# A change to a kernel

A Trainium2 kernel in raw Bass. Each change is traced through the code before it is run; then its result is given, and at the end why.

## The inputs

The reference program's inputs, by name, type and shape:

~~~text
x: float32 [16, 128, 1024]
ctx_1024: float32 [16, 128, 256]
L0_xattn_Wq: float32 [128, 128]
L0_xattn_Wk: float32 [128, 128]
L0_xattn_Wv: float32 [128, 128]
L0_xattn_Wskip: float32 [128, 128]
L0_ffn_gate_Wq: int32 [2752, 512]
L0_ffn_up_Wq: int32 [2752, 512]
L0_ffn_down_Wq: int32 [1024, 1376]
L0_ffn_gate_scale: float32 [2752, 16]
L0_ffn_gate_zero: float32 [2752, 16]
L0_ffn_up_scale: float32 [2752, 16]
L0_ffn_up_zero: float32 [2752, 16]
L0_ffn_down_scale: float32 [1024, 43]
L0_ffn_down_zero: float32 [1024, 43]
~~~

## The kernel

This version passes the check below. Parts that the changes do not touch are left out, as marked.

~~~python
from contextlib import ExitStack
import numpy as np
import concourse.bass as bass
from concourse import mybir
F32 = mybir.dt.float32
F16 = mybir.dt.float16
BF16 = mybir.dt.bfloat16
I32 = mybir.dt.int32
ALU = mybir.AluOpType
ACT = mybir.ActivationFunctionType
X_AXIS = mybir.AxisListType.X
P = 128
B, C, N = 16, 128, 1024
M = 256
# ... lines 15 to 19 left out
H = N // 2
TOK = B * C
J = N // 256
# ... lines 23 to 27 left out
NOUT = 512
W11, W12, W22, S2, S3, S4, S1 = range(7)
X11, X21, X22, T1, T2, T3, T4 = range(7)
X12 = 7
NOP = 7
# ... lines 33 to 36 left out
GT = TOK // GROUPS
# ... lines 38 to 41 left out
def block_of_step(i, which):
    k = (i - 3) // 2
    block = {"between": (k - 1, X21) if i % 2 else (k, X22), "after": (k, X12) if i % 2 else (k, X11)}[which]
    return block if block[0] >= 0 else None
STEPS = B + 1
LAST = B // 2 - 1
XNS2 = 4
LATE = [(LAST, X12), (LAST, X22), (LAST, X11), (LAST, X21)]
NTH_LATE = {u: n for n, u in enumerate(LATE)}
NTH_SPLIT = {u: n for n, u in enumerate(LATE[1:])}
SUMS = [T3, T1, T2, T4]
def nth_sum(k, u):
    return 4 * k + SUMS.index(u)
def first_sum_of_step(i):
    k = (i - 5) // 2
    return [(k, T1 if i % 2 else T4)] if k >= 0 else []
def second_sum_of_step(i):
    k = (i - 5) // 2 if i % 2 else (i - 4) // 2
    return [(k, T2 if i % 2 else T3)] if k >= 0 else []
def turned_in_step(i):
    blocks = [block_of_step(i, w) for w in ("between", "after")]
    between, after = ([u] if u and u[1] != X12 else [] for u in blocks)
    return between + first_sum_of_step(i), after, second_sum_of_step(i)
TURNED = [u for i in range(STEPS) for part in turned_in_step(i) for u in part]
NTH_TURNED = {u: n for n, u in enumerate(TURNED)}
TURNED_LATE = [(LAST - 1, X21), (LAST - 1, T1), (LAST - 1, T2), (LAST - 1, T4)]
NTH_BLOCK = {u: n for n, u in enumerate(u for u in TURNED + TURNED_LATE if u[1] in (X11, X21, X22))}
# ... lines 69 to 72 left out
def uses_of_step(i):
# ... lines 74 to 76 left out
    if i + 1 < B:
        uses += [("keys", i + 1)]
# ... lines 79 to 82 left out
USES = [("keys", 0)] + [use for i in range(STEPS) for use in uses_of_step(i)]
NTH_USE = {use: n for n, use in enumerate(USES)}
XNS = 3
LATER = 2
def build(nc, x, ctx_in, att_weights, packed, grids, scales, zeros, out):
    ctx = ExitStack()
    with ctx:
        def sb(name, shape, dt):
            return ctx.enter_context(nc.sbuf_tensor(name, shape, dt))
        def sem(name):
            return ctx.enter_context(nc.semaphore(name))
        xt = sb("xt", [P, NOP, 2, J, GT], F16)
# ... lines 95 to 98 left out
        quant = sb("quant", [P, JW], I32)
        grid = sb("grid", [P, 2, JW], F32)
        temps = sb("temps", [P, 4, 2, 512], F32)
        park = sb("park", [P, 7168], F32)
        more = sb("more", [P, NOUT], F32)
        stage = sb("stage", [P, STAGES, N], F32)
        places = [stage[:, 0, NOUT:N], stage[:, 1, NOUT:N], more[:, :]]
        part12 = [[places[(g + k) % 3] for k in range(QUADS)] for g in range(2)]
        m1s, u2, s3h, s1h = (temps[:, k // 2, k % 2, :] for k in range(4))
        y_kept = [s3h, s1h]
        act_h, u1 = temps[:, 2, :, :], temps[:, 3, :, :]
        h_hi = park[:, 0:1792].bitcast(F16).rearrange("p (k t) -> p k t", k=7)
        h_lo = park[:, 1792:3584].bitcast(BF16).rearrange("p (k t) -> p k t", k=7)
        w_d = park[:, 3584:7168].bitcast(F16).rearrange("p (a k o) -> p a k o", a=2, k=7)
        hx_hi = w_gu1[:, 0, W22:W22 + 4, :].rearrange("p k t -> p (k t)")
        hx_lo = w_gu1[:, 1, W22:W22 + 4, :].rearrange("p k t -> p (k t)").bitcast(BF16)
        hy_hi = park[:, 0:1024].bitcast(F16)
        hy_lo = park[:, 1792:2816].bitcast(BF16)
        w_last = park[:, 3584:5632].bitcast(F16).rearrange("p (a e o) -> p a e o", a=2, e=2)
        grids_all = w_gu0[:, :, :, :].rearrange("p a o n -> p (a o n)")[:, 0:12 * 344].bitcast(F32).rearrange(
            "p (k n) -> p k n", k=6)
        prob = temps[:, 0:2, :, :].rearrange("p a b n -> p (a b n)").rearrange("p (t m) -> p t m", t=NT)
        xn = [park[:, N * k:N * k + N] for k in range(3)]
        xn2 = park[:, 3072:7168].rearrange("p (s n) -> p s n", s=XNS2)
        x12 = more[:, :].rearrange("p (c r) -> p c r", c=8)
        def row_part(k, u):
            rows = xn2[:, (2 * k + int(u in (X12, X22))) % XNS2, :]
            return rows[:, H:N] if u in (X21, X22) else rows[:, 0:H]
        last_columns = xt[:, :, :, :, :].rearrange("p u a j t -> p u (a j) t").bitcast(F32)[:, :, :, (GT - P) // 2:]
        def mixed(k, u):
            if k < LAST:
                return last_columns[:, u, :, :]
            return stage[:, 1:3, :].rearrange("p s (h c r) -> p (s h) c r", h=2, c=8)[:, u - T1, :, :]
        def xt_of(k, u, part):
            return xt[:, u, part, :, P * k:P * k + P]
        slots_late = [park[:, 1024 + 512 * n:1536 + 512 * n].bitcast(F16).rearrange("p (a j r) -> p a j r", a=2, j=J)
                      for n in range(4)]
        def staged(k, u, part):
            if (k, u) in TURNED_LATE:
                return slots_late[TURNED_LATE.index((k, u))][:, part, :, :]
            return slots[NTH_TURNED[k, u] % SLOTS][:, part, :, :]
        def low_high(k, u, part):
            return staged(k, u, part) if k < LAST else xt_of(k, u, part)
        spare = w_gu1[:, :, :, :].rearrange("p a o n -> p (a o n)").bitcast(F32)
# ... lines 143 to 152 stand in the diff
            "p (s n) -> p s n", n=N)
        def acc(t):
            return spare_acc[:, t, :] if t < B - STAGES else stage[:, t % STAGES, :]
        def row(b):
            return stage[:, b % XROWS, :] if b % XROWS < STAGES else spare[:, 0:1024]
        pow2 = sb("pow2", [P, 16], F32)
        pow2_tmp = sb("pow2_tmp", [P, 8], F32)
        ident = sb("ident", [P, P], F32)
        stats = sb("stats", [P, 2, 2, 6], F32)
        mv = sb("mv", [P, 2, 2, 2], F32)
        var_eps = sb("var_eps", [P, 2], F32)
        rstd = sb("rstd", [P, 2, 2], F32)
        carrier = sb("carrier", [P, 1], F32)
        eps = sb("eps", [P, 1], F32)
        neg_half = sb("neg_half", [P, 1], F32)
        neg_max = sb("neg_max", [P, 2, NTH], F32)
        total = sb("total", [P, 2, NTH], F32)
        inv_total = sb("inv_total", [P, 2, NTH], F32)
        ps = ctx.enter_context(nc.psum_tensor("ps", [P, 8, 512], F32))
        ps_e = [ps[:, 2 * f:2 * f + 2, :].rearrange("p b (t m) -> p (b t) m", m=M) for f in range(2)]
        ps_o = ps[:, 6, :]
        ps_m = ps[:, 7, :]
        def ring_bank(use):
            return ps[:, RING[NTH_USE[use] % 3], :] if use in NTH_USE else ps_m
        s_weights_in = sem("s_weights_in")
        s_more_weights_in = sem("s_more_weights_in")
        s_grids_in = sem("s_grids_in")
        s_first_x_in = [sem("s_first_x_in0"), sem("s_first_x_in1")]
        s_x_in = [sem("s_x_in0"), sem("s_x_in1")]
        s_ctx_in = [sem("s_ctx_in0"), sem("s_ctx_in1")]
        s_raw_in = sem("s_raw_in")
        s_grid_in = sem("s_grid_in")
        s_store = [sem(f"s_store{n}") for n in range(XROWS)]
        s_add11 = [sem("s_add11_0"), sem("s_add11_1")]
        s_add12 = [[sem(f"s_add12_{g}_{n}") for n in range(QUADS)] for g in range(2)]
        s_add2 = [sem("s_add2_0"), sem("s_add2_1")]
        s_acc_in = [sem(f"s_acc_in{n}") for n in range(B)]
        s_out = sem("s_out")
        s_out_end = sem("s_out_end")
        s_last = sem("s_last")
        s_const = sem("s_const")
        s_extreme = sem("s_extreme")
        s_extreme_all = sem("s_extreme_all")
        s_pow2 = sem("s_pow2")
        s_qk = sem("s_qk")
# ... lines 198 to 204 stand in the diff
        s_rstd = [sem("s_rstd1"), sem("s_rstd2")]
        s_xn = sem("s_xn")
        s_xn2 = sem("s_xn2")
        s_mixed = sem("s_mixed")
        s_first_energy = sem("s_first_energy")
        s_first_max = sem("s_first_max")
        s_energy = sem("s_energy")
        s_max = sem("s_max")
        s_exp = sem("s_exp")
        s_inv = sem("s_inv")
        s_prob = sem("s_prob")
        s_prob_t = sem("s_prob_t")
        s_prob_t_sb = sem("s_prob_t_sb")
        s_att = sem("s_att")
        s_res = sem("s_res")
        s_block_hi = sem("s_block_hi")
        s_block_lo = sem("s_block_lo")
        s_turned = [sem(f"s_turned{n}") for n in range(SLOTS)]
        s_turned_late = [sem(f"s_turned_late{n}") for n in range(4)]
        s_xt_ps = sem("s_xt_ps")
        s_xt_hi = sem("s_xt_hi")
        s_xt_lo = sem("s_xt_lo")
        s_x12 = sem("s_x12")
        s_sum_hi = sem("s_sum_hi")
        s_sum_lo = sem("s_sum_lo")
        s_nibble = sem("s_nibble")
# ... lines 231 to 288 left out
        def _(sp):
            def load_batch(i):
                k, par = i // 2, i % 2
                if i >= 2:
                    if i > 2:
                        sp.wait_ge(s_x_in[par], 16 * k - 16 * (par == 0))
                    wait(sp, s_kv, i - 1)
                if i >= XROWS:
                    sp.wait_ge(s_xn2, i - XROWS + 1)
                    sp.wait_ge(s_store[i % XROWS], 16 * (i // XROWS))
                b = batch_of(i)
                if i == 0:
                    for h in range(2):
                        cols = slice(H * h, H * h + H)
                        sp.dma_start(row(0)[:, cols], x[b, :, cols]).then_inc(s_first_x_in[h], 16)
                sp.dma_start(ctx_sb[:, par, :], ctx_in[b, :, :]).then_inc(s_ctx_in[par], 16)
                if i:
                    sp.dma_start(row(i), x[b, :, :]).then_inc(s_x_in[par], 16)
            def store_batch(i):
                sp.wait_ge(s_res, 2 * i + 2)
                sp.dma_start(out[batch_of(i), :, :], row(i)).then_inc(s_store[i % XROWS], 16)
            def load_grid(job, done):
                wait(sp, s_weight, done)
                for g in range(QG):
                    rows = slice(g * P // QG, (g + 1) * P // QG)
                    sp.dma_start(grid[rows, :, :], grids[job, g:g + 1, :, :].to_broadcast([P // QG, 2, JW])
                                 ).then_inc(s_grid_in, 16)
            def load_raw(job, done):
                wait(sp, s_weight_lo, done)
                sp.dma_start(raw[:, :], packed[job, :, :]).then_inc(s_raw_in, 16)
            def turn(units):
                for k, u in units:
                    late = (k, u) in TURNED_LATE
                    done = s_turned_late[TURNED_LATE.index((k, u))] if late else s_turned[NTH_TURNED[k, u] % SLOTS]
                    if u in (X11, X21, X22):
                        sp.wait_ge(s_block_lo, NTH_BLOCK[k, u] + 1)
# ... lines 325 to 330 stand in the diff
                    sp.dma_start(xt[:, u, :, :, P * k:P * k + P].rearrange("p a j t -> p (a j) t"),
                                 src.rearrange("p a j r -> p (a j) r"), transpose=True).then_inc(done, 16)
            def turn_begin(i):
                turn(turned_in_step(i)[0][:1])
            def turn_end(i):
                turn(turned_in_step(i - 1)[2])
                turn(first_sum_of_step(i))
                turn(turned_in_step(i)[1])
            for i in range(B):
                if i >= 4:
                    turn_begin(i - 3)
                load_batch(i)
                if i == 2:
                    for k in range(3):
                        sp.dma_start(grids_all[:, k, :], scales[k, :, :]).then_inc(s_grids_in, 16)
                        sp.dma_start(grids_all[:, 3 + k, :], zeros[k, :, :]).then_inc(s_grids_in, 16)
                if i == 4:
                    load_raw(0, 0)
                    load_grid(0, 0)
                if i >= 4:
                    turn_end(i - 3)
                    store_batch(i - 4)
            for i in range(B - 3, STEPS):
                turn_begin(i)
                if i == B - 1:
                    load_raw(1, 4)
                turn_end(i)
# ... lines 358 to 364 left out
            with sp.Fori(3, 3 * PAIRS + 2, 1) as j:
# ... lines 366 to 369 left out
            sp.wait_ge(s_nibble, 6 * PAIRS + 5)
            load_raw(3 * PAIRS + 3, 0)
            load_grid(3 * PAIRS + 3, 6 * PAIRS + 5)
            def adds_done():
                for s in s_add11 + s_add2:
                    sp.wait_ge(s, 16 * QUADS * PAIRS)
                for s in s_add12[0] + s_add12[1]:
                    sp.wait_ge(s, 16 * PAIRS)
            sp.wait_ge(s_p3, 4 * PAIRS + 2)
            adds_done()
            for t in range(B):
                sp.dma_start(acc(t), out[t, :, :]).then_inc(s_acc_in[t], 16)
            for t in range(B - 1):
                sp.wait_ge(s_last, 2 * t + 2)
                sp.dma_start(out[t, :, :], acc(t)).then_inc(s_out, 16)
            for n, o in enumerate((slice(0, 512), slice(512, 768))):
                sp.wait_ge(s_last, 2 * (B - 1) + n + 1)
                sp.dma_start(out[B - 1, :, o], acc(B - 1)[:, o]).then_inc(s_out, 16)
            sp.wait_ge(s_out, 16 * (B + 1))
            for n in range(XROWS):
                sp.wait_ge(s_store[n], 16 * len(range(n, B, XROWS)))
        @block.gpsimd
        def _(pool):
# ... lines 393 to 399 left out
            def inverse_deviation(which, b):
                count[0] += 1
                par = b % 2
                wait(pool, s_rstd[which], b)
                pool.wait_ge(s_mv[which], b + 1)
                pool.tensor_tensor(var_eps[:, which:which + 1], mv[:, which, par, 1:2], eps[:, :],
                                   ALU.add).then_inc(s_eps, 1)
                pool.wait_ge(s_eps, count[0])
                pool.tensor_tensor(rstd[:, which, par:par + 1], var_eps[:, which:which + 1],
                                   neg_half[:, :], ALU.pow).then_inc(s_rstd[which], 1)
            def sum_lo(k, u):
                n = nth_sum(k, u)
                pool.wait_ge(s_sum_hi, n + 1)
                pool.tensor_tensor(low_high(k, u, 1).rearrange("p j (h r) -> p j h r", h=2),
                                   mixed(k, u).rearrange("p (j h) r -> p j h r", h=2),
                                   low_high(k, u, 0).rearrange("p j (h r) -> p j h r", h=2), ALU.subtract
                                   ).then_inc(s_sum_lo, 1)
# ... lines 417 to 422 left out
            for i in range(1, STEPS):
                k = (i - 5) // 2
                if k >= 0:
                    pool.wait_ge(s_inv, min(2 * i + 1, 2 * B))
                    sum_lo(k, T3 if i % 2 else T2)
                    sum_lo(k, T1 if i % 2 else T4)
# ... lines 429 to 431 left out
            for u in SUMS:
                sum_lo(LAST - 1, u)
            for u in SUMS:
                sum_lo(LAST, u)
# ... lines 436 to 453 left out
                if at % 2:
                    if k < QUADS:
                        add11(QUADS * group + k)
                elif k >= 1:
                    add2(QUADS * group + k - 1)
                    add12(QUADS * group + k - 1)
            def fourth_block(group):
                pool.wait_ge(s_h1, 2 * group + 2)
                wait(pool, s_h_lo, 7 * (group - 1) + S1H + 1)
                pool.tensor_tensor(s1h, u1[:, 0, :], u1[:, 1, :], ALU.add).then_inc(s_h_sum1, 1)
            for n in range(XROWS):
                pool.wait_ge(s_store[n], 16 * len(range(n, B, XROWS)))
            for group in range(2 * PAIRS):
                if group:
                    fourth_block(group)
                for at in range(1, 11):
                    adds(group, at)
        @block.tensor
        def _(pe):
            def bank_free(use):
                n = NTH_USE[use] - len(RING)
                if n >= 0:
                    use_over(n)
            def use_over(n):
                kind, *of = USES[n]
                if kind == "probs":
# ... lines 480 to 486 stand in the diff
                pe.wait_ge(s_ctx_in[par], 16 * (b // 2) + 16)
                bank_free(("keys", b))
                pe.matmul(bank[:, 0:M], qk_t, ctx_sb[:, par, :], start=True, stop=True)
                for h in range(2):
                    mm = pe.matmul(bank[:, M + C * h:M + C * h + C], ctx_sb[:, par, P * h:P * h + P],
                                   w_att[:, 2, :], start=True, stop=True)
                mm.then_inc(s_kv, 1)
            def probs_transposed(b, f):
                pe.wait_ge(s_prob, 2 * b + f + 1)
                for h in range(2):
                    bank_free(("probs", b, f, h))
                    bank = ring_bank(("probs", b, f, h))
                    for t in range(NTH):
                        mm = pe.transpose(bank[:, P * t:P * t + P],
# ... lines 501 to 514 stand in the diff
            def block_transposed(unit):
                k, u = unit
                second = u in (X12, X22)
                pe.wait_ge(s_xn2, 2 * k + 1 + int(second))
                if u == X12:
                    use_over(max(n for n in range(len(USES)) if n % 3 == 2))
                elif u == X22:
                    pe.wait_ge(s_x12, 1)
                else:
                    pe.wait_ge(s_xt_lo, NTH_SPLIT[unit])
                bank = ps_m
                for j in range(J):
                    mm = pe.transpose(bank[:, P * j:P * j + P], row_part(k, u)[:, P * j:P * j + P], ident[:, :])
                mm.then_inc(s_xt_ps, 1)
# ... lines 529 to 539 stand in the diff
                pe.matmul(ps_o[:, 0:P], ident[:, :], ident[:, :], start=True, stop=True)
            pe.wait_ge(s_weights_in, 16)
            pe.matmul(ps_m[:, 0:C], w_att[:, 1, :], w_att[:, 0, :], start=True, stop=True).then_inc(s_qk, 1)
            pe.wait_ge(s_qk_sb, 1)
            pe.wait_ge(s_more_weights_in, 16)
            keys_values(0)
            for i in range(4):
                if i != 1:
                    energies(i, 0)
                if i >= 1:
                    values(i - 1, 0)
                energies(i, 1)
                if i >= 1:
                    probs_transposed(i - 1, 1)
                keys_values(i + 1)
                if i == 0:
                    energies(1, 0)
                if i >= 1:
                    values(i - 1, 1)
                probs_transposed(i, 0)
            for i in range(4, B):
                energies(i, 0)
                values(i - 1, 0)
                energies(i, 1)
                probs_transposed(i - 1, 1)
                if i + 1 < B:
                    keys_values(i + 1)
                values(i - 1, 1)
                probs_transposed(i, 0)
            def product(e, g, w, xb, bank, fresh):
                cols = slice(512 * g, 512 * g + 512)
                n = 0
                for j in range(J):
                    for wp, xp in ((0, 0), (0, 1), (1, 0)):
                        mm = pe.matmul(bank, w_gu[e][:, wp, w, P * j:P * j + P], xt[:, xb, xp, j, cols],
                                       start=(fresh and n == 0), stop=(n == 3 * J - 1), skip_group_check=not fresh)
                        n += 1
                return mm
            def instance(n, e, g, lo, after):
# ... lines 579 to 587 left out
                product(e, g, S2, T2, b, True).then_inc(s_p6, 1)
# ... lines 589 to 598 left out
                product(e, g, S1, T1, c, True).then_inc(s_p5, 1)
                after(4)
                pe.wait_ge(s_u2, n + 1)
                product(e, g, W22, T4, b, False).then_inc(s_p4, 1)
                after(5)
                pe.wait_ge(s_c22, n + 1)
                product(e, g, S4, X22, c, False).then_inc(s_p3, 1)
# ... lines 606 to 688 left out
            turned(NTH_TURNED[3, T4] + 1)
# ... lines 690 to 696 left out
            pe.wait_ge(s_sum_lo, 4 * (LAST + 1))
# ... lines 698 to 707 left out
            def y_term(at, w, xb, fresh):
                g = at // 2
                cols = slice(512 * g, 512 * g + 512)
                n = 0
                for j in range(J):
                    for wp, xp in ((0, 0), (0, 1), (1, 0)):
                        mm = pe.matmul(ps[:, at, :], w_gu[1][:, wp, w, P * j:P * j + P], xt[:, xb, xp, j, cols],
                                       start=(fresh and n == 0), stop=(n == 3 * J - 1), skip_group_check=not fresh)
                        n += 1
                return mm
# ... lines 718 to 724 left out
            def y_second(g):
# ... lines 726 to 729 left out
                y_term(2 * g + 1, W11, T1, True)
                y_term(2 * g + 1, W12, X22, False).then_inc(s_y, 1)
# ... lines 732 to 736 left out
            def last_down(t):
# ... lines 738 to 741 left out
                for oh in range(2):
# ... lines 743 to 748 left out
                    for n, (h, w) in enumerate(products):
                        mm = pe.matmul(bank, h, w, start=(n == 0 and t < 2), stop=(t >= 2 and n == 3),
                                       skip_group_check=True)
                    if t >= 2:
                        mm.then_inc(s_down, 1)
# ... lines 754 to 762 left out
            def last_halves(t):
                if t % QUADS == 0:
                    pe.wait_ge(s_ylo_up, t // QUADS + 1)
                rows = slice(P * t, P * t + P)
                for oh in range(2):
                    o, half = slice(NOUT * oh, NOUT * oh + NOUT), slice(HALF * oh, HALF * oh + HALF)
                    if t >= 2:
                        bank_read(t, oh)
                    mm = pe.matmul(ps[:, last_bank(t, oh), :], hy_lo[half, rows], w_last[half, oh, 1, o],
                                   start=(t >= 2), stop=(t < 2), skip_group_check=True)
                    if t < 2:
                        mm.then_inc(s_down, 1)
            y_shared(0)
            y_shared(1)
            for g in range(GROUPS):
                y_first(g)
                y_second(g)
            pe.wait_ge(s_weight_lo, 12 * PAIRS + 8)
            pe.wait_ge(s_weight_up, 1)
            last_down(0)
            last_down(1)
            last_halves(0)
            last_halves(1)
            for t in range(2, B, 2):
                last_halves(t)
                last_halves(t + 1)
                last_down(t)
                last_down(t + 1)
        @block.scalar
        def _(act):
# ... lines 793 to 806 stand in the diff
                    act.copy(prob_t(f, h), ring_bank(("probs", b, f, h)).rearrange("p (c r) -> p c r", c=8)).then_inc(s_prob_t_sb, 1)
            def exponentials(b, f):
                if b or f:
                    act.wait_ge(s_max, 2 * b + f + 1)
                for t in range(NTH):
                    if b == 0 and f == 0 and t % 2 == 0:
                        act.wait_ge((s_first_max, s_max)[t // 2], 1)
                    ex = act.activation(prob[:, NTH * f + t, :], ps_e[f][:, t, :], ACT.Exp,
                                        bias=neg_max[:, f, t:t + 1], accum_out=total[:, f, t:t + 1])
                ex.then_inc(s_exp, 1)
            def block_hi(unit):
                k, u = unit
                act.wait_ge(s_xt_ps, NTH_LATE[unit] + 1)
                if u == X12:
                    act.wait_ge(s_turned[MORE_SLOT], 16 * slot_uses(MORE_SLOT, len(TURNED)))
                    act.copy(more[:, :], ps_m).then_inc(s_x12, 1)
                else:
                    act.copy(xt_of(k, u, 0), ps_m.rearrange("p (j r) -> p j r", j=J)).then_inc(s_xt_hi, 1)
            def staging_free(k, u):
                if (k, u) in TURNED_LATE:
                    act.wait_ge(s_att, 2 * B - 2)
                else:
                    n = NTH_TURNED[k, u]
                    wait(act, s_turned[n % SLOTS], 16 * (n // SLOTS))
            def row_hi(k, u):
                act.wait_ge(s_xn2, 2 * k + 1 + int(u == X22))
                staging_free(k, u)
                act.copy(staged(k, u, 0), row_part(k, u).rearrange("p (j r) -> p j r", j=J)).then_inc(s_block_hi, 1)
            def sum_hi(k, u):
                act.wait_ge(s_mixed, nth_sum(k, u) + 1)
                if k == LAST:
                    act.wait_ge(s_sum_lo, nth_sum(LAST - 1, u) + 1)
                else:
                    staging_free(k, u)
                act.copy(low_high(k, u, 0).rearrange("p j (h r) -> p j h r", h=2),
                         mixed(k, u).rearrange("p (j h) r -> p j h r", h=2)).then_inc(s_sum_hi, 1)
            def normalize_probs(b, f):
                act.wait_ge(s_inv, 2 * b + f + 1)
                for t in range(NTH):
                    pr = prob[:, NTH * f + t, :]
                    pn = act.activation(pr, pr, ACT.Copy, scale=inv_total[:, f, t:t + 1])
                pn.then_inc(s_prob, 1)
# ... lines 849 to 864 stand in the diff
                row_hi(*block_of_step(i, "between"))
                if i < B:
                    exponentials(i, 0)
                for unit in first_sum_of_step(i):
                    sum_hi(*unit)
                probs_out(i - 1, 1)
                if i < B:
                    normalize_probs(i, 0)
# ... lines 873 to 881 stand in the diff
                    normalize_probs(i, 1)
                for unit in second_sum_of_step(i):
                    sum_hi(*unit)
            def even_step(i):
                row_hi(*block_of_step(i, "between"))
                if i < B:
                    exponentials(i, 0)
                for unit in first_sum_of_step(i):
                    sum_hi(*unit)
                if i < B:
                    normalize_probs(i, 0)
                probs_out(i - 1, 1)
                if i < B:
# ... lines 895 to 903 stand in the diff
                    sum_hi(*unit)
                if i < B:
                    normalize_probs(i, 1)
            def w_hi(e, first, n):
                return w_gu[e][:, 0, first:first + n, :].rearrange("p o n -> p (o n)")
            q = quant[:, :].bitcast(F32)
            r = raw[:, :].bitcast(F32)
            def plain_hi(weight, e, half=None):
                if half != 1:
                    act.wait_ge(s_weight, weight + 1)
                    act.copy(w_hi(e, W11, 1), q[:, 0:512]).then_inc(s_weight_hi, 1)
                if half != 0:
                    act.wait_ge(s_weight, weight + 2)
                    act.copy(w_hi(e, W12, 2), r).then_inc(s_weight_hi, 1)
            def mixed_hi(comb, e, half):
                act.wait_ge(s_comb, comb + 3 + half)
                act.copy(w_hi(e, (S2, S4)[half], 2), (q, r)[half]).then_inc(s_weight_hi, 1)
            def down_plain_hi(j, free, half=None):
                wait(act, s_down3, free)
                if half != 1:
                    act.wait_ge(s_weight, 2 * j + 1)
                    act.copy(w_d[:, 0, B11, :], q[:, 0:512]).then_inc(s_weight_hi, 1)
                if half != 0:
                    act.wait_ge(s_weight, 2 * j + 2)
                    act.copy(w_d[:, 0, B21:B22 + 1, :].rearrange("p k o -> p (k o)"), r).then_inc(s_weight_hi, 1)
            def down_mixed_hi(j, half):
                act.wait_ge(s_comb, 4 * j + 2 * half + 2)
# ... lines 931 to 938 stand in the diff
                elif i % 2:
                    odd_step(i)
                else:
                    even_step(i)
                if i in (9, 10):
                    plain_hi(0, 0, i - 9)
                elif i in (13, 14):
                    mixed_hi(0, 0, i - 13)
            def m1_copy(n):
                act.wait_ge(s_p1, n + 1)
                wait(act, s_h0, n)
                act.copy(m1s, ps[:, 0, :]).then_inc(s_m1, 1)
            def silu0(n, e, lo):
                act.wait_ge(s_c11, n + 1)
                wait(act, s_h_lo, lo)
                act.activation(act_h[:, e, :], ps[:, 0, :], ACT.Silu, scale=pow2[:, 8:9]).then_inc(s_silu0, 1)
            def silu1(n, e):
                act.wait_ge(s_c12, n + 1)
                act.activation(u1[:, e, :], u1[:, e, :], ACT.Silu, scale=pow2[:, 8:9]).then_inc(s_silu1, 1)
            def h_block_hi(group, block):
                n = 2 * group + (0 if block == A11 else 1)
                if block in (A11, A12):
                    act.wait_ge(s_h0, n + 1)
                    src = act_h[:, int(block == A12), :]
                elif block == A22:
                    act.wait_ge(s_h1, n + 1)
# ... lines 965 to 974 left out
                act.copy(h_hi[:, block, :], src).then_inc(s_h_hi, 1)
# ... lines 976 to 1061 left out
            def first_instances():
                m1_copy(0)
                row_hi(LAST - 1, X21)
                sum_hi(LAST - 1, T1)
                plain_hi(2, 1, 0)
                sum_hi(LAST - 1, T2)
# ... lines 1068 to 1070 left out
                sum_hi(LAST - 1, T4)
# ... lines 1072 to 1075 left out
                sum_hi(LAST, T3)
# ... lines 1077 to 1083 left out
                for u in SUMS[1:]:
                    sum_hi(LAST, u)
# ... lines 1086 to 1148 left out
            def hx_block_hi(at):
                act.wait_ge((s_h0, s_h1)[at % 2], n0 + at // 2 + 1)
                act.copy(hx_hi[:, 512 * at:512 * at + 512], (act_h, u1)[at % 2][:, at // 2, :]).then_inc(s_hx_hi, 1)
# ... lines 1152 to 1161 left out
            for nib, src in enumerate((q, r)):
                act.wait_ge(s_weight, 6 * PAIRS + 3 + nib)
                act.copy(w_hi(1, nib, 1), src[:, 0:512]).then_inc(s_weight_hi, 1)
# ... lines 1165 to 1177 left out
            act.copy(w_last[:, 0, 0, :], q).then_inc(s_weight_hi, 1)
            hx_block_hi(2)
            def y_copy(g):
                act.wait_ge(s_y_shared, g + 1)
                act.copy(y_kept[g], ps[:, 2 * g, :]).then_inc(s_y_copy, 1)
# ... lines 1183 to 1193 left out
            def y_hi(at):
                cols = slice(512 * at, 512 * at + 512)
                act.wait_ge(s_yh, at + 1)
                act.copy(hy_hi[HALF:P, cols], act_h[0:HALF, at % 2, :])
                act.copy(hy_hi[0:HALF, cols], act_h[0:HALF, at % 2, :]).then_inc(s_yhi, 1)
            def y_lo_up(at):
                cols = slice(512 * at, 512 * at + 512)
                act.wait_ge(s_ylo, at + 1)
                act.copy(hy_lo[HALF:P, cols], hy_lo[0:HALF, cols]).then_inc(s_ylo_up, 1)
# ... lines 1203 to 1209 left out
            act.copy(w_last[:, 0, 1, :], q).then_inc(s_weight_hi, 1)
            act.copy(w_last[HALF:P, 1, 1, :], q[HALF:P, :]).then_inc(s_weight_up, 1)
# ... lines 1212 to 1223 left out
        def _(dve):
# ... lines 1225 to 1267 left out
            def normalize(which, b):
                dve.wait_ge(s_rstd[which], b + 1)
                if which == 0 and b >= XNS:
                    dve.wait_ge(s_att, 2 * (b - XNS) + 2)
                src, dst, done = ((row(b), xn[b % XNS], s_xn),
# ... lines 1273 to 1279 left out
            def maxima(b, f):
                if b == 0 and f == 0:
                    dve.wait_ge(s_first_energy, 1)
                    dve.tensor_reduce(neg_max[:, 0, 0:2], ps_e[0][:, 0:2, :], X_AXIS, ALU.max, negate=True
                                      ).then_inc(s_first_max, 1)
                    dve.wait_ge(s_energy, 1)
                    dve.tensor_reduce(neg_max[:, 0, 2:4], ps_e[0][:, 2:4, :], X_AXIS, ALU.max, negate=True
# ... lines 1287 to 1289 left out
                dve.tensor_reduce(neg_max[:, f, :], ps_e[f], X_AXIS, ALU.max, negate=True).then_inc(s_max, 1)
            def block_lo(unit):
                k, u = unit
                if k < LAST:
                    dve.wait_ge(s_block_hi, NTH_BLOCK[unit] + 1)
                    dve.tensor_tensor(staged(k, u, 1), row_part(k, u).rearrange("p (j r) -> p j r", j=J),
                                      staged(k, u, 0), ALU.subtract).then_inc(s_block_lo, 1)
                else:
                    dve.wait_ge(s_xt_hi, NTH_SPLIT[unit] + 1)
                    dve.tensor_tensor(xt_of(k, u, 1), ps_m.rearrange("p (j r) -> p j r", j=J), xt_of(k, u, 0),
                                      ALU.subtract).then_inc(s_xt_lo, 1)
            def sum_of_blocks(k, u):
                unit = (k, {T3: X22, T1: X11, T2: X11, T4: X21}[u])
                if k < LAST:
                    x_u, other = (row_part(*v).rearrange("p (c r) -> p c r", c=8) for v in (unit, (k, X12)))
                    dve.wait_ge(s_xn2, 2 * k + 1 + int(u in (T3, T1)))
                    wait(dve, s_sum_lo, nth_sum(k - 1, u) + 1)
                else:
                    x_u, other = ps_m.rearrange("p (c r) -> p c r", c=8), x12
# ... lines 1309 to 1311 left out
                if u in (T3, T1):
                    if k == LAST:
                        dve.wait_ge(s_x12, 1)
                else:
                    dve.wait_ge(s_mixed, nth_sum(k, {T2: T3, T4: T2}[u]) + 1)
                a, b, op = {T3: (x_u, other, ALU.subtract), T1: (other, x_u, ALU.subtract),
                            T2: (x_u, mixed(k, T3), ALU.add), T4: (x_u, mixed(k, T2), ALU.subtract)}[u]
                dve.tensor_tensor(mixed(k, u), a, b, op).then_inc(s_mixed, 1)
            def block_done(unit):
                k, u = unit
                for t in {X12: (), X22: (T3,), X11: (T1, T2), X21: (T4,)}[u]:
# ... lines 1323 to 1325 left out
            def add_attention(b, f):
                dve.wait_ge(s_att, 2 * b + f + 1)
                part = row(b)[:, H * f:H * f + H]
                dve.tensor_tensor(part, ps_o, part, ALU.add).then_inc(s_res, 1)
# ... lines 1330 to 1408 left out
            def minus_zero(t_int, n, cols=slice(0, JW)):
                dve.wait_ge(s_nibble, n)
                dve.tensor_tensor(t_int.bitcast(F32)[:, cols], t_int[:, cols], grid[:, 1, cols],
                                  ALU.subtract).then_inc(s_minus_zero, 1)
            def times_scale(t, n, power, cols=slice(0, JW)):
                dve.wait_ge(s_minus_zero, n)
                dve.scalar_tensor_tensor(out=t[:, cols], in0=t[:, cols], scalar=pow2[:, power:power + 1],
                                         in1=grid[:, 0, cols], op0=ALU.mult, op1=ALU.mult).then_inc(s_weight, 1)
# ... lines 1417 to 1546 left out
            def add_to(part, bank):
                return dve.scalar_tensor_tensor(out=part, in0=ps[:, bank, :], scalar=pow2[:, 10:11], in1=part,
# ... lines 1549 to 1632 left out
                if late:
                    h_block_lo(own, A11)
                gap(3)
                work(3)
                c22_out(n)
                gap(4)
                work(4)
                c21_out(n)
                h0_out(n, 1)
                h_block_lo(own, S3H)
                gap(5)
                work(5)
                c12_out(n, 1)
                h_block_lo(own, A12)
                work(6)
            def end_of(n, e):
                def before():
                    h1_out(n, e)
                return before
            def first_instances():
                u1_out(0, 0, 0)
                times_scale(q, 3, 6)
                normalize(1, B - 1)
                block_done((LAST - 1, X21))
                u2_out(0)
                times_scale(r, 4, 6)
                dve.wait_ge(s_turned[2], 16 * slot_uses(2, len(TURNED)))
                plain_lo(1, 4, 0)
                c22_out(0)
                block_done(LATE[1])
                plain_lo(1, 4, 1)
                first_sums(4, 4)
                c21_out(0)
                second_sums(4, 0)
                block_done(LATE[2])
                mixed_lo(1, 4, 0)
                h0_out(0, 0)
                second_sums(4, 1)
                c12_out(0, 0)
                block_done(LATE[3])
                u1_out(1, 1, 0)
                mixed_lo(1, 4, 1)
                h1_out(0, 0)
                last_sum(0)
                for done in s_turned_late:
                    dve.wait_ge(done, 16)
                h_block_lo(0, A11)
                job_nibbles(2)
                u2_out(1)
                dve.wait_ge(s_grid_in, 16 * QG * 3)
                minus_zero(q_int, 5)
                c22_out(1)
                minus_zero(r_int, 6)
                times_scale(q, 5, 7)
                c21_out(1)
                h0_out(1, 1)
                times_scale(r, 6, 7)
                c12_out(1, 1)
                down_plain_lo(2, 0)
                h_block_lo(0, S3H)
                h_block_lo(0, A12)
                h1_out(1, 1)
                first_sum_of_second()
                dve.wait_ge(s_h_sum1, 1)
                u1_out(2, 0, 1)
                first_sums_of_h(0)
                down_first_sums(2)
            def second_up(p):
                def work(at):
                    if at == 0:
# ... lines 1703 to 1815 left out
            def hx_block_lo(at):
                cols = slice(512 * at, 512 * at + 512)
                dve.wait_ge(s_hx_hi, at + 1)
                dve.tensor_tensor(hx_lo[:, cols], (act_h, u1)[at % 2][:, at // 2, :], hx_hi[:, cols], ALU.subtract
# ... lines 1820 to 1830 left out
            def y_lo(at):
                cols = slice(512 * at, 512 * at + 512)
                dve.wait_ge(s_yhi, at + 1)
                dve.tensor_tensor(hy_lo[0:HALF, cols], act_h[0:HALF, at % 2, :], hy_hi[0:HALF, cols],
# ... lines 1835 to 1861 left out
            def add_last(t):
                dve.wait_ge(s_acc_in[t], 16)
                for oh in range(2):
                    dve.wait_ge(s_down, 2 * t + oh + 1)
                    pieces = 2 if (t, oh) == (B - 1, 1) else 1
                    for n in range(pieces):
                        cols = slice(NOUT // pieces * n, NOUT // pieces * (n + 1))
                        part = acc(t)[:, NOUT * oh:NOUT * oh + NOUT][:, cols]
                        dve.scalar_tensor_tensor(out=part, in0=ps[:, (6, 4, 2, 0)[t % 4] + oh, cols],
                                                 scalar=pow2[:, 10:11], in1=part,
# ... lines 1872 to 1883 left out
def kernel(x, ctx_1024, L0_xattn_Wq, L0_xattn_Wk, L0_xattn_Wv, L0_xattn_Wskip, L0_ffn_gate_Wq, L0_ffn_up_Wq,
# ... lines 1885 to 1890 left out
    def gate_up_layout(gate, up, rows):
        a = np.stack([np.asarray(gate), np.asarray(up)])
        a = a.reshape(2, INTER, J, rows)
        full = a[:, :cut].reshape(2, PAIRS, P, 2, J, rows).transpose(1, 3, 5, 0, 4, 2)
        tile_x = a[:, cut:cut_y].reshape(2, P // 2, 2, J, rows).transpose(4, 0, 3, 2, 1)
        tile_y = a[:, cut_y:].reshape(2, P // 4, 2, J, rows).transpose(4, 3, 0, 2, 1).reshape(rows, 1, J, P)
# ... lines 1897 to 1910 left out
    arrays = {
        "x": np.asarray(x),
        "ctx": np.asarray(ctx_1024),
        "att_weights": np.stack([np.asarray(L0_xattn_Wq), np.asarray(L0_xattn_Wk), np.asarray(L0_xattn_Wv).T,
# ... lines 1915 to 1926 left out
    out = nc.dram_tensor("out", (B, C, N), F32, kind="ExternalOutput").ap()
# ... lines 1928 to 1930 left out
~~~

## The check

Each version is built for the chip and then run in the instruction-level simulator with its race detector on. The run must end, and the outputs must be finite and agree with the reference within bounds. A version can fail by a data race, a semaphore race, a deadlock, NaN or inf, wrong values, a read of memory that it has not written, or a refusal by the build. The simulator fills memory that was never written with NaN and refuses most reads of bytes that still belong to an earlier tile.

## Change 1, to the kernel above

~~~diff
--- before.py
+++ after.py
@@ -143,10 +143,12 @@
         ctx_sb = spare[:, 1024:1536].rearrange("p (s m) -> p s m", s=2)
         slots = [space.bitcast(F16).rearrange("p (a j r) -> p a j r", a=2, j=J)
                  for space in (temps[:, 2, 0, :], temps[:, 2, 1, :], spare[:, 1536:2048], more[:, :])]
-        kk = [last_columns[:, X22, J * s:J * s + J, :] for s in range(2)]
+        keys_and_values = [xt[:, u, :, :, P * (LAST - 1):P * LAST].rearrange("p a j t -> p (a j) t").bitcast(F32)
+                           for u in (T1, T2, T4)]
+        kk = [place[:, 0:J, :] for place in keys_and_values]
         def prob_t(f, h):
             return temps[:, 3, h, :].rearrange("p (c r) -> p c r", c=8) if f else last_columns[:, (X11, X21)[h], :, :]
-        v_t = [spare[:, at:at + 256].rearrange("p (h c) -> p h c", h=2) for at in (2048, 2304, 3200)]
+        v_t = [[place[:, J + 2 * h:J + 2 * h + 2, :] for h in range(2)] for place in keys_and_values]
         w_att = spare[:, 2560:3072].rearrange("p (w c) -> p w c", w=4)
         qk_t = spare[:, 3072:3200]
         spare_acc = xt[:, T2:T4 + 1, :, :, :].rearrange("p u a j t -> p (u a j t)").bitcast(F32).rearrange(
@@ -198,7 +200,6 @@
         s_qk_sb = sem("s_qk_sb")
         s_kv = sem("s_kv")
         s_kk_sb = sem("s_kk_sb")
-        s_vt_sb = sem("s_vt_sb")
         s_stat = [sem("s_stat1"), sem("s_stat2")]
         s_mv = [sem("s_mv1"), sem("s_mv2")]
         s_eps = sem("s_eps")
@@ -325,6 +326,7 @@
                     else:
                         sp.wait_ge(s_sum_lo, nth_sum(k, u) + 1)
                     if late:
+                        sp.wait_ge(s_att, 2 * B)
                         src = slots_late[TURNED_LATE.index((k, u))]
                     else:
                         src = slots[NTH_TURNED[k, u] % SLOTS]
@@ -480,7 +482,7 @@
                     b, f, h = of
                     pe.wait_ge(s_prob_t_sb, 4 * b + 2 * f + h + 1)
                 else:
-                    pe.wait_ge(s_vt_sb, of[0] + 1)
+                    pe.wait_ge(s_kk_sb, of[0] + 1)
             def keys_values(b):
                 par = b % 2
                 bank = ring_bank(("keys", b))
@@ -501,14 +503,13 @@
                                           prob[:, NTH * f + t, P * h:P * h + P], ident[:, :])
                     mm.then_inc(s_prob_t, 1)
             def energies(b, f):
-                par = b % 2
                 if f == 0:
                     pe.wait_ge(s_kk_sb, b + 1)
                     pe.wait_ge(s_xn, b + 1)
                 wait(pe, s_exp, 2 * b + f - 1)
                 for t in range(NTH):
                     cols = slice(P * (NTH * f + t), P * (NTH * f + t) + P)
-                    mm = pe.matmul(ps_e[f][:, t, :], xn[b % XNS][:, cols], kk[par], start=True, stop=True)
+                    mm = pe.matmul(ps_e[f][:, t, :], xn[b % XNS][:, cols], kk[b % 3], start=True, stop=True)
                     if b == 0 and f == 0 and t == 1:
                         mm.then_inc(s_first_energy, 1)
                 mm.then_inc(s_energy, 1)
@@ -529,11 +530,9 @@
             def values(b, f):
                 wait(pe, s_res, 2 * b + f)
                 pe.matmul(ps_o, w_att[:, 3, :], xn[b % XNS][:, H * f:H * f + H], start=True, stop=False)
-                if f == 0:
-                    pe.wait_ge(s_vt_sb, b + 1)
                 for h in range(2):
                     pe.wait_ge(s_prob_t_sb, 4 * b + 2 * f + h + 1)
-                    mm = pe.matmul(ps_o, v_t[b % 3][:, h, :], prob_t(f, h), start=False, stop=(h == 1))
+                    mm = pe.matmul(ps_o, v_t[b % 3][h], prob_t(f, h), start=False, stop=(h == 1))
                 mm.then_inc(s_att, 1)
             pe.wait_ge(s_const, 4)
             for _ in range(WARM_UP):
@@ -793,14 +792,12 @@
             act.dma_start(w_att[:, 0:2, :], att_weights[:, 0:2, :]).then_inc(s_weights_in, 16)
             act.dma_start(w_att[:, 2:4, :], att_weights[:, 2:4, :]).then_inc(s_more_weights_in, 16)
             act.wait_ge(s_qk, 1)
-            act.copy(qk_t, ps_m[:, 0:C]).then_inc(s_qk_sb, 1)
-            def keys_out(b):
+            act.mul(qk_t, ps_m[:, 0:C], float(C) ** -0.5).then_inc(s_qk_sb, 1)
+            def keys_values_out(b):
                 act.wait_ge(s_kv, b + 1)
-                act.mul(kk[b % 2], ring_bank(("keys", b))[:, 0:M].rearrange("p (j r) -> p j r", j=J), float(C) ** -0.5).then_inc(s_kk_sb, 1)
-            def values_out(b):
                 wait(act, s_att, 2 * b - 4)
-                act.copy(v_t[b % 3], ring_bank(("keys", b))[:, M:M + 2 * C].rearrange(
-                    "p (h c) -> p h c", h=2)).then_inc(s_vt_sb, 1)
+                act.copy(keys_and_values[b % 3], ring_bank(("keys", b)).rearrange("p (c r) -> p c r", c=8)
+                         ).then_inc(s_kk_sb, 1)
             def probs_out(b, f):
                 for h in range(2):
                     act.wait_ge(s_prob_t, 4 * b + 2 * f + h + 1)
@@ -849,16 +846,13 @@
             def early_step(i):
                 exponentials(i, 0)
                 if i == 0:
-                    keys_out(1)
+                    keys_values_out(1)
                 normalize_probs(i, 0)
                 if i >= 1:
                     probs_out(i - 1, 1)
                 exponentials(i, 1)
                 if i > 0:
-                    keys_out(i + 1)
-                    values_out(i + 1)
-                else:
-                    values_out(1)
+                    keys_values_out(i + 1)
                 probs_out(i, 0)
                 normalize_probs(i, 1)
             def odd_step(i):
@@ -873,9 +867,7 @@
                 if i < B:
                     exponentials(i, 1)
                 if i + 1 < B:
-                    keys_out(i + 1)
-                if i + 1 < B:
-                    values_out(i + 1)
+                    keys_values_out(i + 1)
                 if i < B:
                     probs_out(i, 0)
                 if i < B:
@@ -895,9 +887,7 @@
                     exponentials(i, 1)
                 row_hi(*block_of_step(i, "after"))
                 if i + 1 < B:
-                    keys_out(i + 1)
-                if i + 1 < B:
-                    values_out(i + 1)
+                    keys_values_out(i + 1)
                 if i < B:
                     probs_out(i, 0)
                 for unit in second_sum_of_step(i):
@@ -931,8 +921,7 @@
                 first = (T1D, T4D)[half]
                 act.copy(w_d[:, 0, first:first + 2, :].rearrange("p k o -> p (k o)"), (q, r)[half]
                          ).then_inc(s_weight_hi, 1)
-            keys_out(0)
-            values_out(0)
+            keys_values_out(0)
             for i in range(STEPS):
                 if i < 4:
                     early_step(i)
~~~

### Trace

1. Hunks in order.
   - `kk` leaves `last_columns[:, X22]` and `v_t` leaves `spare`. Both move into `keys_and_values`, three places in `xt` at u = T1, T2, T4, columns `P * (LAST - 1):P * LAST`.
   - `s_vt_sb` is removed.
   - SP adds `sp.wait_ge(s_att, 2 * B)` before each late turn.
   - `use_over` for a keys bank waits on `s_kk_sb`.
   - `energies` reads `kk[b % 3]`.
   - `values` drops its wait and reads `v_t[b % 3][h]`.
   - The ACT engine scales `qk_t`, and `keys_values_out` does one copy of the ring bank.
   - The early, odd, even and opening call sites each call it once.

2. Shapes. LAST = 16 // 2 - 1 = 7 and J = 1024 // 256 = 4. `xt_of` with k up to 7 needs GT of at least 1024, and TOK = 2048 fits GROUPS = 2. The slice is columns 768:896, 128 fp16 values or 64 fp32 values after the bitcast. The (a j) dim has 8 entries with one uniform step of GT, so each place is [P, 8, 64], 512 fp32. The start and the GT step are even in fp16 elements, so the fp32 view is aligned. u = 3, 4, 6 lie below NOP = 7.

3. Does the merged copy put columns where the readers look? `keys_values` writes keys to `bank[:, 0:M]`, 256 columns, and values to `M + C * h`, starting at 256 and 384. With `"p (c r) -> p c r", c=8`, r is 64. Keys are c = 0..3, which is `place[:, 0:J, :]`. Values h = 0 are c = 4..5 and h = 1 are c = 6..7, which is `place[:, J + 2 * h:J + 2 * h + 2, :]`. Everything lines up.

4. Is the scale kept? The old code multiplied keys by `float(C) ** -0.5` on the way out. Now `act.mul(qk_t, ps_m[:, 0:C], float(C) ** -0.5)` scales the stationary operand of the keys matmul alone. Values come from `ctx_sb` and `w_att[:, 2, :]` and stay unscaled, as before. The product is linear, so only rounding changes.

5. Operand legality. The copy reads PSUM fp32 and writes SBUF fp32 with 64-element runs, the pattern that `probs_out` uses to reach `last_columns`. For `kk`, the moving operand stays [P, 4, 64]. For `v_t`, the stationary operand becomes [P, 2, 64] with a step of GT/2 = 512 fp32, where it was 128 contiguous columns. The Trainium skill's SBUF page gives an operand one start address and step/count pairs for up to four dims, partitions coming from dim 0. Both later steps stay within the row. 512 fits the 16-bit step. No printed line shows another three-dim stationary operand, so a builder refusal remains a small unknown.

6. Who else uses columns 768:896 of T1, T2 and T4 during attention? `mixed(k, u)` for k < LAST and `prob_t(0, h)` live in `last_columns`, columns 896:1024. Turns of block k write `P * k:P * k + P`, so only k = 6 touches the places. `second_sum_of_step(16)` gives k = (16-4)//2 = 6, T3, which is not a place. T1 and T2 at i = 15 have k = 5, and T4 at i = 16 has k = (16-5)//2 = 5. So (6, T1), (6, T2) and (6, T4) are only in `TURNED_LATE`. `spare_acc` also overlaps `xt`, but its loads follow `s_p3` near the end. No overlap appears during attention.

7. Late turns against the last readers. Batch 15 is in place 0 (T1), 13 in place 1 (T2), 14 in place 2 (T4). `values(b, f)` increments `s_att` once, so 2 * B = 32 means that `values(15, 1)` has completed, and with it every earlier matmul, since the TensorE page has matmuls completing in program order. The wait comes before `sp.dma_start(xt[:, u, ...` for each late unit. Ordered.

8. Can that wait lock SP? Store and load lines 358 to 364 are left out, so SP order around the late turns is unseen. The first late unit is (6, X21), which already needs `s_block_lo`. That needs `row_hi(LAST - 1, X21)`, which ACT issues after `m1_copy(0)`, and that waits for `s_p1`, produced by the first instance product on PE. The late turns were likely already later than `values(15, 1)`; the new wait then adds no new dependence for SP to be stuck on.

9. Reuse of places. `keys_values_out(b)` waits `s_kv >= b + 1` and `s_att >= 2 * b - 4`.
   - b = 0, 1, 2 give -4, -2, 0; those are first writes, and `values_out` used the same `wait` helper with them.
   - b = 3 waits for 2: `values(0, 1)` is done, place 0 free, and `energies(0, ·)` came earlier on PE.
   - b = 9 waits for 14 = 2 * 6 + 2: `values(6, 1)` done.
   - b = 15 waits for 26: `values(12, 1)` done.
   
   Both the keys and values readers of b - 3 are covered.

10. The wait on `s_att` now precedes the keys copy. Does that close a cycle? In step i ACT calls `keys_values_out(i + 1)`, needing 2i - 2, that is `values(i - 2, 1)`. PE issues it in its pass i - 1, before `energies(i, 1)`. ACT has already passed `exponentials(i, 1)`, which needs those energies through `s_max`. For i = 9, `s_att` 16 is `values(7, 1)`, in PE pass 8. It has already been met.
    The last call is b = 15 at i = 14; at i = 15 and 16 the `i + 1 < B` guard skips it.

11. Step 0. ACT does `exponentials(0, 0)`, then `keys_values_out(1)`, with `s_kv >= 2`. PE does `energies(0, 0)`, `energies(0, 1)`, `keys_values(1)`, then `energies(1, 0)` waiting `s_kk_sb >= 2`. Neither `energies(0, 1)` (its wait is `s_exp` at 0) nor `keys_values(1)` needs a later ACT step in printed lines. Some uses lines are hidden, but a keys use is now freed no later than by the former `s_vt_sb`, because the values copy has moved earlier.

12. The removed waits. `values(b, 0)` no longer waits, yet `energies(b, 0)` on the same queue waited `s_kk_sb >= b + 1`, and that increment now sits on the copy that writes both halves. For b = 0, `energies(0, 0)` precedes `values(0, 0)` in pass 1. For b = 15, `energies(15, 0)` is in the last printed pass, while the `values(15, ·)` lines are left out but need its probabilities.
    Bank release: `s_kk_sb >= of[0] + 1` means that the whole 512-column bank has been read. All printed uses of `s_vt_sb` are gone.

13. Weighing. Layout, scaling, reuse and ordering all close. The riskiest new access is the late DMA transpose writing over the T1, T2 and T4 places, closed by `sp.wait_ge(s_att, 2 * B)`. What remains is the builder's view of a split stationary operand and of the widening bitcast on a strided slice. The forecast is a pass.

Verdict before the run: it passes the check (chance of passing: 85 in 100).

### Result

The version was refused by the build.

~~~text
AssertionError: matmul: the stationary operand (lhsT) lowers to [[28672, 128], [512, 2], [1, 64]], which must be a [K, M] pattern with exactly one free dimension (got 3 dims including the partition dim); slice or rearrange lhsT so its free dims merge (the compiler back end: "RHS AP can only have one free dimension")
  line 1917, in kernel: build(nc, *args, out)
  line 473, in build: @block.tensor
  line 549, in _: values(i - 1, 0)
  line 535, in values: mm = pe.matmul(ps_o, v_t[b % 3][h], prob_t(f, h), start=False, stop=(h == 1))
~~~

## Trying a fix

The builder refuses the stationary operand of `values(0, 0)`. Step 5 weighed this pattern but left it open. Its row step is 7 * 2 * 4 * 1024 / 2 = 28672 fp32. A block gives 64 fp32 per run and GT / 2 = 512 to the next, so 128 value columns lower to [512, 2], [1, 64]: two free dimensions that cannot merge. The change's `v_t` line set this off. `kk` is split alike, but is the moving operand, and `energies(0, 0)` was built before. This repair gives each 128 columns one run, which no such block of `xt` holds. The former `spare` ranges do, and the change gives them to nothing else. The keys keep their three places; two copies share `s_kk_sb`. Splitting each product by output rows would instead alter its accumulation group.

~~~diff
--- before.py
+++ after.py
@@ -149,5 +149,5 @@
         def prob_t(f, h):
             return temps[:, 3, h, :].rearrange("p (c r) -> p c r", c=8) if f else last_columns[:, (X11, X21)[h], :, :]
-        v_t = [[place[:, J + 2 * h:J + 2 * h + 2, :] for h in range(2)] for place in keys_and_values]
+        v_t = [spare[:, at:at + 256].rearrange("p (h c) -> p h c", h=2) for at in (2048, 2304, 3200)]
         w_att = spare[:, 2560:3072].rearrange("p (w c) -> p w c", w=4)
         qk_t = spare[:, 3072:3200]
@@ -533,5 +533,5 @@
                 for h in range(2):
                     pe.wait_ge(s_prob_t_sb, 4 * b + 2 * f + h + 1)
-                    mm = pe.matmul(ps_o, v_t[b % 3][h], prob_t(f, h), start=False, stop=(h == 1))
+                    mm = pe.matmul(ps_o, v_t[b % 3][:, h, :], prob_t(f, h), start=False, stop=(h == 1))
                 mm.then_inc(s_att, 1)
             pe.wait_ge(s_const, 4)
@@ -797,6 +797,7 @@
                 act.wait_ge(s_kv, b + 1)
                 wait(act, s_att, 2 * b - 4)
-                act.copy(keys_and_values[b % 3], ring_bank(("keys", b)).rearrange("p (c r) -> p c r", c=8)
-                         ).then_inc(s_kk_sb, 1)
+                bank = ring_bank(("keys", b))
+                act.copy(kk[b % 3], bank[:, 0:M].rearrange("p (j r) -> p j r", j=J))
+                act.copy(v_t[b % 3], bank[:, M:M + 2 * C].rearrange("p (h c) -> p h c", h=2)).then_inc(s_kk_sb, 1)
             def probs_out(b, f):
                 for h in range(2):
~~~

Each stationary operand is again 128 adjacent columns. The second copy carries the only increment, as the last copy in `y_hi` does, so `s_kk_sb` still counts one per batch and covers both halves and the bank's release. The wait for `2 * b - 4` guards both three-deep buffers. No memory is added. What remains is a fault the refusal hid, such as a left-out user of the key places or of `s_vt_sb`. A pass is likely. Chance of passing: 86 in 100.

The patched version passed the check.

The run confirms that contiguous value columns in `spare` build and that the key places pass the check with the shared `s_kk_sb`; it was simulated, not run on a chip. The patch cures the fault and adds no order. It gives up two parts of the change: the values' move out of `spare` and the single copy of the ring bank. The key places and the wait for `2 * B` were not tested singly.

## Why change 1 failed

The rule that decides the case comes from the builder's message: a stationary operand is a [K, M] pattern whose free dims must merge into one. The message puts the limit on `lhsT`, and the patched version builds with the moving operands `kk[b % 3]` and `prob_t(0, h)` split. Before the change, `v_t` lay in `spare` in ranges of 256 fp32, and `v_t[b % 3][:, h, :]` was one run of 128, which met the rule.

On a chip. The build refuses this version, so no program exists and nothing reaches a chip.

The trace in hindsight. Step 5 went wrong. It worked out the refused shape correctly, [P, 2, 64] "with a step of GT/2 = 512 fp32, where it was 128 contiguous columns", and then let it through on the general operand layout: "one start address and step/count pairs for up to four dims". That layout says what an operand encoding can hold; it was taken, unchecked, as the rule for a matmul's `lhsT`. The step also noted that no printed line shows another stationary operand with three dims, and set the risk of a refusal down as "a small unknown". Step 13 then ranked the late DMA transpose as the riskiest new access and forecast a pass; the refusal came at the split stationary operand, which it listed only as what remains.

The printed stationary operands, such as `qk_t`, `ctx_sb[:, par, P * h:P * h + P]`, `w_att[:, 3, :]` and the old `v_t[b % 3][:, h, :]`, each have one run of columns, while split patterns appear on the moving side. That contrast pointed at the fault, and testing whether the two free dims merge needed one line.

The scaling and reuse in steps 4 and 9 recount correctly on the printed lines, and the patched version, which keeps both, passed. Step 8 claims more than those lines show: neither the place of `values(15, 1)` on PE nor the product that increments `s_p1` is printed, so "already later than `values(15, 1)`" is an inference.

To carry over. When a change moves the stationary operand of a matmul without DoubleRow into a strided place, multiply out its free dims: unless they merge into one, this builder refuses it, even where the same split pattern is accepted as the moving operand.
